# Group statistics limited to the channel blocks at hand, DMA queues redistributed, and the last output block stored in pieces

A Trainium2 kernel in Tile, reviewed for correctness before it was run.

## The reference

~~~python
import numpy as np
import jax
import jax.numpy as jnp
def _softmax(x, axis=-1):
    return jax.nn.softmax(x, axis=axis)
def _gelu(x):
    return jax.nn.gelu(x, approximate=True)
def _silu(x):
    return jax.nn.silu(x)
def _sigmoid(x):
    return jax.nn.sigmoid(x)
def _layernorm(x, axis=-1, eps=1e-5):
    m = jnp.mean(x, axis=axis, keepdims=True)
    v = jnp.var(x, axis=axis, keepdims=True)
    return (x - m) / jnp.sqrt(v + eps)
def _scatter_add(tgt, idx, src, axis=0):
    return tgt.at[idx].add(src)
def _segment_sum(src, seg, n):
    return jax.ops.segment_sum(src, seg, n)
kernel_name = 'mk_conv_preact_d2_conv_nchw384_dd8255'
def setup_inputs(seed: int = 0):
    np.random.seed(seed)
    _w = jnp.asarray
    def _rec_inputs():
        import jax
        import jax.numpy as jnp
        _gk = jax.random.key(seed)
        x = -0.0003483 + 1 * jax.random.normal(jax.random.fold_in(_gk, 1), (1, 384, 192, 192), jnp.float32)
        return x
    x = _rec_inputs()
    def _L0_conv_setup():
        import jax, jax.numpy as jnp
        import numpy as np
        from jax import lax
        DIM = 384
        HEADS = 8
        DS = 2
        def _topk_softmax(attn, kk):
            idx = lax.top_k(attn, kk)[1]
            mask = jax.nn.one_hot(idx, attn.shape[-1], dtype=attn.dtype).sum(-2)
            return jax.nn.softmax(jnp.where(mask > 0, attn, -jnp.inf), axis=-1)
        key = jax.random.key(seed)
        ks = jax.random.split(key, 6)
        d = DIM
        x = jax.random.normal(ks[0], (1, d, 192, 192), jnp.float32)
        w_qkv = jax.random.normal(ks[1], (3 * d, d), jnp.float32) * 0.02
        b_qkv = jnp.zeros((3 * d,), jnp.float32)
        w_dw = jax.random.normal(ks[2], (3 * d, 1, 3, 3), jnp.float32) * 0.1
        b_dw = jnp.zeros((3 * d,), jnp.float32)
        w_proj = jax.random.normal(ks[3], (d, d), jnp.float32) * 0.02
        b_proj = jnp.zeros((d,), jnp.float32)
        temperature = jnp.ones((HEADS, 1, 1), jnp.float32)
        a1 = jnp.array([0.2], jnp.float32)
        a2 = jnp.array([0.2], jnp.float32)
        a3 = jnp.array([0.2], jnp.float32)
        a4 = jnp.array([0.2], jnp.float32)
        return {'x': x, 'w_qkv': w_qkv, 'b_qkv': b_qkv, 'w_dw': w_dw, 'b_dw': b_dw, 'w_proj': w_proj, 'b_proj': b_proj, 'temperature': temperature, 'a1': a1, 'a2': a2, 'a3': a3, 'a4': a4}
    _L0_conv_all = _L0_conv_setup()
    _L0_conv_in = {k: v for k, v in _L0_conv_all.items() if k in ('w_qkv', 'b_qkv', 'w_dw', 'b_dw', 'w_proj', 'b_proj', 'temperature', 'a1', 'a2', 'a3', 'a4', )}
    del _L0_conv_all
    def _L1_conv_setup():
        import jax, jax.numpy as jnp
        import numpy as np
        from jax import lax
        C = 384
        EPS = 1e-05
        BRANCHES = [(5, 1), (7, 1), (5, 2), (3, 3), (3, 4), (3, 5)]
        def dwconv(x, w, dilation):
            k = w.shape[-1]
            pad = (dilation * (k - 1) + 1) // 2
            return lax.conv_general_dilated(x, w, window_strides=(1, 1), padding=[(pad, pad), (pad, pad)], rhs_dilation=(dilation, dilation), dimension_numbers=('NCHW', 'OIHW', 'NCHW'), feature_group_count=C)
        def bn_apply(y, bn):
            gamma, beta, mean, var = (bn[0], bn[1], bn[2], bn[3])
            scale = gamma * lax.rsqrt(var + EPS)
            shift = beta - mean * scale
            return y * scale[None, :, None, None] + shift[None, :, None, None]
        key = jax.random.key(seed)
        ks = jax.random.split(key, 16)
        inp = {}
        inp['x'] = jax.random.normal(ks[0], (16, C, 64, 64), dtype=jnp.float32)
        inp['w0'] = jax.random.normal(ks[1], (C, 1, 13, 13), dtype=jnp.float32) * 0.05
        for i, (k, _r) in enumerate(BRANCHES):
            inp[f'w{i + 1}'] = jax.random.normal(ks[2 + i], (C, 1, k, k), dtype=jnp.float32) * 0.05
        for i in range(7):
            inp[f'bn{i}'] = jax.random.uniform(ks[8 + i], (4, C), dtype=jnp.float32, minval=0.05, maxval=1.0)
        return inp
    _L1_conv_all = _L1_conv_setup()
    _L1_conv_in = {k: v for k, v in _L1_conv_all.items() if k in ('w0', 'w1', 'w2', 'w3', 'w4', 'w5', 'w6', 'bn0', 'bn1', 'bn2', 'bn3', 'bn4', 'bn5', 'bn6', )}
    del _L1_conv_all
    return {
        "x": x,
        "L0_conv_w_qkv": _L0_conv_in["w_qkv"],
        "L0_conv_b_qkv": _L0_conv_in["b_qkv"],
        "L0_conv_w_dw": _L0_conv_in["w_dw"],
        "L0_conv_b_dw": _L0_conv_in["b_dw"],
        "L0_conv_w_proj": _L0_conv_in["w_proj"],
        "L0_conv_b_proj": _L0_conv_in["b_proj"],
        "L0_conv_temperature": _L0_conv_in["temperature"],
        "L0_conv_a1": _L0_conv_in["a1"],
        "L0_conv_a2": _L0_conv_in["a2"],
        "L0_conv_a3": _L0_conv_in["a3"],
        "L0_conv_a4": _L0_conv_in["a4"],
        "L1_conv_w0": _L1_conv_in["w0"],
        "L1_conv_w1": _L1_conv_in["w1"],
        "L1_conv_w2": _L1_conv_in["w2"],
        "L1_conv_w3": _L1_conv_in["w3"],
        "L1_conv_w4": _L1_conv_in["w4"],
        "L1_conv_w5": _L1_conv_in["w5"],
        "L1_conv_w6": _L1_conv_in["w6"],
        "L1_conv_bn0": _L1_conv_in["bn0"],
        "L1_conv_bn1": _L1_conv_in["bn1"],
        "L1_conv_bn2": _L1_conv_in["bn2"],
        "L1_conv_bn3": _L1_conv_in["bn3"],
        "L1_conv_bn4": _L1_conv_in["bn4"],
        "L1_conv_bn5": _L1_conv_in["bn5"],
        "L1_conv_bn6": _L1_conv_in["bn6"],
    }
def reference(x, L0_conv_w_qkv, L0_conv_b_qkv, L0_conv_w_dw, L0_conv_b_dw, L0_conv_w_proj, L0_conv_b_proj, L0_conv_temperature, L0_conv_a1, L0_conv_a2, L0_conv_a3, L0_conv_a4, L1_conv_w0, L1_conv_w1, L1_conv_w2, L1_conv_w3, L1_conv_w4, L1_conv_w5, L1_conv_w6, L1_conv_bn0, L1_conv_bn1, L1_conv_bn2, L1_conv_bn3, L1_conv_bn4, L1_conv_bn5, L1_conv_bn6):
    import jax
    import jax.numpy as jnp
    def _L0_conv_ref(x, w_qkv, b_qkv, w_dw, b_dw, w_proj, b_proj, temperature, a1, a2, a3, a4):
        import jax, jax.numpy as jnp
        import numpy as np
        from jax import lax
        DIM = 384
        HEADS = 8
        DS = 2
        def _topk_softmax(attn, kk):
            idx = lax.top_k(attn, kk)[1]
            mask = jax.nn.one_hot(idx, attn.shape[-1], dtype=attn.dtype).sum(-2)
            return jax.nn.softmax(jnp.where(mask > 0, attn, -jnp.inf), axis=-1)
        b, c, h, w = x.shape
        qkv = jnp.einsum('bchw,oc->bohw', x, w_qkv) + b_qkv[None, :, None, None]
        hs, ws = (h // DS, w // DS)
        qkv = qkv.reshape(b, 3 * c, hs, DS, ws, DS).max(axis=(3, 5))
        qkv = lax.conv_general_dilated(qkv, w_dw, (1, 1), 'SAME', feature_group_count=3 * c, dimension_numbers=('NCHW', 'OIHW', 'NCHW'))
        qkv = qkv + b_dw[None, :, None, None]
        q, k, v = jnp.split(qkv, 3, axis=1)
        hw = hs * ws
        C = c // HEADS
        q = q.reshape(b, HEADS, C, hw)
        k = k.reshape(b, HEADS, C, hw)
        v = v.reshape(b, HEADS, C, hw)
        q = q / jnp.clip(jnp.linalg.norm(q, axis=-1, keepdims=True), 1e-12)
        k = k / jnp.clip(jnp.linalg.norm(k, axis=-1, keepdims=True), 1e-12)
        attn = jnp.einsum('bhcn,bhdn->bhcd', q, k) * temperature[None]
        out = _topk_softmax(attn, C // 2) @ v * a1 + _topk_softmax(attn, C * 2 // 3) @ v * a2 + _topk_softmax(attn, C * 3 // 4) @ v * a3 + _topk_softmax(attn, C * 4 // 5) @ v * a4
        out = out.reshape(b, c, hs, ws)
        out = jax.nn.gelu(out, approximate=False)
        out = jnp.repeat(jnp.repeat(out, DS, axis=2), DS, axis=3)
        out = jnp.einsum('bchw,oc->bohw', out, w_proj) + b_proj[None, :, None, None]
        return out
    def _L1_conv_ref(x, w0, w1, w2, w3, w4, w5, w6, bn0, bn1, bn2, bn3, bn4, bn5, bn6):
        import jax, jax.numpy as jnp
        import numpy as np
        from jax import lax
        C = 384
        EPS = 1e-05
        BRANCHES = [(5, 1), (7, 1), (5, 2), (3, 3), (3, 4), (3, 5)]
        def dwconv(x, w, dilation):
            k = w.shape[-1]
            pad = (dilation * (k - 1) + 1) // 2
            return lax.conv_general_dilated(x, w, window_strides=(1, 1), padding=[(pad, pad), (pad, pad)], rhs_dilation=(dilation, dilation), dimension_numbers=('NCHW', 'OIHW', 'NCHW'), feature_group_count=C)
        def bn_apply(y, bn):
            gamma, beta, mean, var = (bn[0], bn[1], bn[2], bn[3])
            scale = gamma * lax.rsqrt(var + EPS)
            shift = beta - mean * scale
            return y * scale[None, :, None, None] + shift[None, :, None, None]
        out = bn_apply(dwconv(x, w0, 1), bn0)
        ws = (w1, w2, w3, w4, w5, w6)
        bns = (bn1, bn2, bn3, bn4, bn5, bn6)
        for (k, r), w, bn in zip(BRANCHES, ws, bns):
            out = out + bn_apply(dwconv(x, w, r), bn)
        return out
    def _gn(v, G=32, eps=1e-5):
        B_, C_, H_, W_ = v.shape
        g = v.reshape(B_, G, C_ // G, H_, W_)
        m = jnp.mean(g, axis=(2, 3, 4), keepdims=True)
        s = jnp.var(g, axis=(2, 3, 4), keepdims=True)
        return ((g - m) / jnp.sqrt(s + eps)).reshape(v.shape)
    def _ln_c(v, eps=1e-6):
        m = jnp.mean(v, axis=1, keepdims=True)
        s = jnp.var(v, axis=1, keepdims=True)
        return (v - m) / jnp.sqrt(s + eps)
    def _ln_t(v, eps=1e-5):
        m = jnp.mean(v, axis=-1, keepdims=True)
        s = jnp.var(v, axis=-1, keepdims=True)
        return (v - m) / jnp.sqrt(s + eps)
    def _to_tokens(v):
        B_, C_, H_, W_ = v.shape
        return v.reshape(B_, C_, H_ * W_).transpose(0, 2, 1)
    def _from_tokens(t, like):
        B_, C_, H_, W_ = like.shape
        return t.transpose(0, 2, 1).reshape(B_, C_, H_, W_)
    x = x + _L0_conv_ref(_gn(x), L0_conv_w_qkv, L0_conv_b_qkv, L0_conv_w_dw, L0_conv_b_dw, L0_conv_w_proj, L0_conv_b_proj, L0_conv_temperature, L0_conv_a1, L0_conv_a2, L0_conv_a3, L0_conv_a4)
    x = x + _L1_conv_ref(_gn(x), L1_conv_w0, L1_conv_w1, L1_conv_w2, L1_conv_w3, L1_conv_w4, L1_conv_w5, L1_conv_w6, L1_conv_bn0, L1_conv_bn1, L1_conv_bn2, L1_conv_bn3, L1_conv_bn4, L1_conv_bn5, L1_conv_bn6)
    return x
~~~

## The kernel before

This version passed the check below.

Parts that the change does not touch are left out, as marked.

~~~python
from contextlib import ExitStack
import concourse.bass as bass
import concourse.tile as tile
from concourse import mybir
from concourse._compat import with_exitstack
F32 = mybir.dt.float32
AF = mybir.ActivationFunctionType
ALU = mybir.AluOpType
AX = mybir.AxisListType
PSUM = bass.MemoryType.PSUM
DRAM = bass.MemoryType.DRAM
P = 128
C = 384
NJ = C // P
H = W = 192
HW = H * W
HS = WS = 96
NG = 32
HEADS = 8
CH = C // HEADS
NPR = HEADS // 2
KEEP = (CH // 2, CH * 2 // 3, CH * 3 // 4, CH * 4 // 5)
BRANCHES = ((5, 1), (7, 1), (5, 2), (3, 3), (3, 4), (3, 5))
K0 = 13
PAD = K0 // 2
NS = 112
UQ = 4
MR = H // UQ
BR, BC = 8, 16
NT, NBQ = H // BR, W // BC
NQ = MR + 3
NGR = 5
CC = 8
NE = 4
ME = MR // NE
TE = NT // NE
WP = W + 16
ZS = 24 * BC
AV_BLOCKS = [
# ... lines 40 to 50 left out
def tile_attn_then_large_kernel_conv(ctx: ExitStack, tc: tile.TileContext, a: dict, out: bass.AP):
    nc = tc.nc
    x = a["x"]
    const = ctx.enter_context(tc.tile_pool(name="const", bufs=1))
    dram = ctx.enter_context(tc.tile_pool(name="dram", bufs=1, space=DRAM))
    sums = dram.tile([C, HS * WS], F32, name="sums")
    pds = [dram.tile([2, P, HS // 2 * WS], F32, name=f"pd{j}") for j in range(NJ)]
    zds = [dram.tile([P, UQ * 32, ZS], F32, name=f"zd{j}") for j in range(NJ)]
    KX = BC - 1 + K0 + 32 - K0
    wfd = dram.tile([C, KX * K0], F32, name="wfd")
    ident = const.tile([P, P], F32, name="ident")
    nc.sync.dma_start(out=ident, in_=a["ident"])
    gm = const.tile([P, NJ, NG], F32, name="gm")
    nc.sync.dma_start(out=gm, in_=a["gm"].rearrange("(j p) g -> p j g", p=P))
    gmt = const.tile([NG, C], F32, name="gmt")
    nc.sync.dma_start(out=gmt, in_=a["gmt"])
    shift = const.tile([P, NJ], F32, name="shift")
    def rsqrt(pool, v, eps, name, least=None):
        shape = list(v.shape)
        ve = pool.tile(shape, F32, name=f"{name}_ve")
        if least is None:
            nc.vector.tensor_scalar(ve, v, eps, None, ALU.add)
        else:
            nc.vector.tensor_scalar(ve, v, least, None, ALU.max)
        sd = pool.tile(shape, F32, name=f"{name}_sd")
        nc.scalar.activation(sd, ve, AF.Sqrt)
        r = pool.tile(shape, F32, name=f"{name}_r")
        nc.vector.reciprocal(r, sd)
        t = pool.tile(shape, F32, name=f"{name}_t")
        nc.vector.tensor_mul(t, r, r)
        nc.vector.tensor_mul(t, t, ve)
        nc.vector.tensor_scalar(t, t, -0.5, 1.5, ALU.mult, ALU.add)
        nc.vector.tensor_mul(r, r, t)
        return r
    def group_stats(pool, psum, mv, name):
        ps = psum.tile([NG, 1], F32, tag="gs", name=f"{name}_ps")
        for j in range(NJ):
            nc.tensor.matmul(ps, lhsT=gm[:, j, :], rhs=mv[:, j, 0:1], start=(j == 0), stop=(j == NJ - 1))
        mean = pool.tile([NG, 1], F32, name=f"{name}_mean")
        nc.vector.tensor_copy(mean, ps)
        yield
        yield
        pb = psum.tile([P, NJ, 1], F32, tag="gs", name=f"{name}_pb")
        for j in range(NJ):
            nc.tensor.matmul(pb[:, j], lhsT=gmt[:, j * P : (j + 1) * P], rhs=mean, start=True, stop=True)
        s = pool.tile([P, NJ, 1], F32, name=f"{name}_s")
        nc.vector.tensor_sub(s, mv[:, :, 0:1], pb)
        nc.vector.tensor_mul(s, s, s)
        nc.vector.tensor_add(s, s, mv[:, :, 1:2])
        yield
        yield
        pv = psum.tile([NG, 1], F32, tag="gs", name=f"{name}_pv")
        for j in range(NJ):
            nc.tensor.matmul(pv, lhsT=gm[:, j, :], rhs=s[:, j], start=(j == 0), stop=(j == NJ - 1))
        var = pool.tile([NG, 1], F32, name=f"{name}_var")
        nc.vector.tensor_copy(var, pv)
        r = rsqrt(pool, var, 1e-5, name)
        sb = pool.tile([NG, 2], F32, name=f"{name}_sb")
        nc.vector.tensor_copy(sb[:, 0:1], r)
        nc.vector.scalar_tensor_tensor(sb[:, 1:2], mean, -1.0, r, ALU.mult, ALU.mult)
        yield
        yield
        pc = psum.tile([P, NJ, 2], F32, tag="gs", name=f"{name}_pc")
        for j in range(NJ):
            nc.tensor.matmul(pc[:, j], lhsT=gmt[:, j * P : (j + 1) * P], rhs=sb, start=True, stop=True)
        return pc
    def in_one(gen):
        while True:
# ... lines 119 to 122 left out
    R = 4
    NB = HS // R
    SR = 2
    ctx_x = ExitStack()
    ax = ctx_x.enter_context(tc.tile_pool(name="ax", bufs=4, side="right"))
    xts = {}
    def load(B, sb):
        row0 = (B % NB * R + sb * SR) * 2
        xt = ax.tile([P, NJ, 2 * SR * W], F32, tag="xt", name=f"xt_{B}_{sb}")
        nc.sync.dma_start(
            out=xt,
            in_=x[:, row0 * W : (row0 + 2 * SR) * W].rearrange("(j p) n -> p j n", p=P),
        )
        xts[B, sb] = xt
    gn0 = const.tile([P, NJ, 2], F32, name="gn0")
    mv0 = const.tile([P, NJ, 2], F32, name="mv0")
    with (
        tc.tile_pool(name="s1", bufs=1) as s1,
        tc.tile_pool(name="sx", bufs=10) as sx,
        tc.tile_pool(name="s_ps", bufs=2, space=PSUM) as s_ps,
        tc.manual_schedule(),
    ):
# ... lines 145 to 147 left out
        FX = 2 * R * 2 * W
        FB = 1536
        NX = (HW - FX) // FB
        NS0 = 2 * 2 * 2
        stats = s1.tile([P, NJ, NS0 + NX * (FB // 512), 6], F32, name="stats")
        bn = s1.tile([P, NJ, 4, 7], F32, name="bn")
        nc.gpsimd.dma_start(
            out=bn.rearrange("p j q i -> p j (q i)"), in_=a["bn"].rearrange("(j p) s -> p j s", p=P)
        )
        wf = s1.tile([P, NJ, KX, K0], F32, name="wf")
        nc.gpsimd.memset(wf, 0.0)
        wbs = []
        for i, (k, _) in enumerate(((K0, 1),) + BRANCHES):
            wb = s1.tile([P, NJ, k, k], F32, name=f"wb{i}")
            nc.gpsimd.dma_start(
                out=wb.rearrange("p j a b -> p j (a b)"), in_=a[f"w{i}"].rearrange("(j p) s -> p j s", p=P)
            )
            wbs.append(wb)
        xss = []
        def load_block(n):
            j, b = divmod(n, NX)
            xt = sx.tile([P, FB], F32, name=f"xs_{n}", tag="xs")
            eng = nc.sync if n % 2 == 0 else nc.scalar
            eng.dma_start(out=xt, in_=x[j * P : (j + 1) * P, FX + b * FB : FX + (b + 1) * FB])
            xss.append(xt)
        for n in range(10):
            load_block(n)
        scale = rsqrt(s1, bn[:, :, 3, :], 1e-5, "bn")
        nc.vector.tensor_mul(scale, scale, bn[:, :, 0, :])
        sh = s1.tile([P, NJ, 7], F32, name="sh")
        nc.vector.tensor_mul(sh, bn[:, :, 2, :], scale)
        nc.vector.tensor_sub(sh, bn[:, :, 1, :], sh)
        nc.vector.tensor_reduce(shift, sh, AX.X, ALU.add)
        c0 = BC - 1
        for j in range(NJ):
            nc.gpsimd.tensor_scalar(wf[:, j, c0 : c0 + K0, :], wbs[0][:, j], scale[:, j, 0:1], None, ALU.mult)
            for i, (k, r) in enumerate(BRANCHES):
                o = PAD - r * (k - 1) // 2
                n = r * (k - 1) + 1
                zv = wf[:, j, c0 + o : c0 + o + n : r, o : o + n : r]
                wb = wbs[i + 1][:, j]
                nc.gpsimd.tensor_scalar(wb, wb, scale[:, j, i + 1 : i + 2], None, ALU.mult)
                nc.gpsimd.tensor_add(zv, zv, wb)
        nc.gpsimd.dma_start(
            out=wfd.rearrange("(j p) s -> p j s", p=P), in_=wf.rearrange("p j x y -> p j (x y)")
        )
# ... lines 194 to 198 left out
        for n in range(NJ * NX):
# ... lines 200 to 203 left out
            if n + 10 < NJ * NX:
                load_block(n + 10)
            if b == NX - 1:
                nc.vector.bn_aggr(mv0[:, j, :], stats[:, j].rearrange("p n s -> p (n s)"))
        nc.vector.tensor_copy(gn0, in_one(group_stats(s1, s_ps, mv0, "g0")))
    mv1 = const.tile([P, NJ, 2], F32, name="mv1")
    pre = const.tile([P, NJ, 2], F32, name="pre")
    bpj = const.tile([P, NJ], F32, name="bpj")
    quarter = const.tile([P, NJ], F32, name="quarter")
    ctx_l1 = ExitStack()
    with ExitStack() as ctx_v:
        vpool = ctx_v.enter_context(tc.tile_pool(name="vpool", bufs=1))
        NM = 3 * NJ
        P2 = 2 * CH
        NEG = -(2.0**127)
        v = vpool.tile([P, NJ, HS, WS], F32, name="v")
        ssq = vpool.tile([P, 2 * NJ, NB], F32, name="ssq")
        bd = vpool.tile([P, NJ, C], F32, name="bd")
        ctx_a, ctx_qk = ExitStack(), ExitStack()
        gps = ctx_a.enter_context(tc.tile_pool(name="gram", bufs=1, space=PSUM))
        gram = gps.tile([2 * CH, NPR, 2 * CH], F32, name="gram")
        a2 = ctx_a.enter_context(tc.tile_pool(name="a2", bufs=1))
        aw = ctx_a.enter_context(tc.tile_pool(name="aw", bufs=1))
        qkvps = ctx_a.enter_context(tc.tile_pool(name="qkvps", bufs=2, space=PSUM))
        a1 = ctx_qk.enter_context(tc.tile_pool(name="a1", bufs=1))
        trps = ctx_qk.enter_context(tc.tile_pool(name="trps", bufs=2, space=PSUM))
        jps = ctx_qk.enter_context(tc.tile_pool(name="jps", bufs=1, space=PSUM))
        wqk = a1.tile([P, NJ, 2 * C], F32, name="wqk")
        wv = a2.tile([P, NJ, C], F32, name="wv")
        wqkv = a["wqkvT"].rearrange("(j p) o -> p j o", p=P)
        nc.sync.dma_start(out=wqk, in_=wqkv[:, :, : 2 * C])
        nc.sync.dma_start(out=wv, in_=wqkv[:, :, 2 * C :])
        bq = a2.tile([P, NM], F32, name="bq")
        nc.scalar.dma_start(out=bq, in_=a["b_qkv"])
        wd = a2.tile([P, NM, 9], F32, name="wd")
        nc.scalar.dma_start(out=wd, in_=a["w_dw"].rearrange("(m p) t -> p m t", p=P))
        bdw = a2.tile([P, NM], F32, name="bdw")
        nc.scalar.dma_start(out=bdw, in_=a["b_dw"])
        free = v.rearrange("p j h w -> p (j h w)")
        ZQ = 32 * NJ // NB
        gap = free[:, 3 * ZQ * K0 * BC : 3 * ZQ * K0 * BC + 7 * BC]
        nc.gpsimd.memset(gap, 0.0)
        def clear(n):
            j, n = divmod(n, 2 * UQ)
            u, below = divmod(n, 2)
            o, k = ((4 + u + K0) * BC, 7 - u) if below else (0, 4 + u)
            zd = zds[j]
            nc.gpsimd.dma_start(
                out=bass.AP(
                    zd.tensor, zd.offset + u * 32 * ZS + o, [[UQ * 32 * ZS, P], [ZS, 32], [1, k * BC]]
                ),
                in_=gap[:, : k * BC].unsqueeze(1).to_broadcast([P, 32, k * BC]),
            )
        pool_t = []
        for m in range(NM):
            pt = (a1 if m < 2 * NJ else a2).tile([P, R + 2, WS + 2], F32, name=f"pooled{m}")
# ... lines 260 to 268 left out
        def add_up(B, sb, j):
# ... lines 270 to 272 left out
            t = aw.tile([P, SR, WS], F32, tag="sum", name="sum", bufs=2)
# ... lines 274 to 280 left out
        def project(B, m, sb):
            ps = qkvps.tile([P, SR, 512], F32, tag="qkv", name="qkv")
# ... lines 283 to 294 left out
        def pool(m, sb, ps):
            mx = aw.tile([P, SR, WS], F32, tag="mx", name="mx", bufs=2)
# ... lines 297 to 306 left out
        def begin(b, m):
# ... lines 308 to 311 left out
            else:
                acc = a1.tile([P, R + 1, WS], F32, name=f"acc_{b}_{m}", tag="acc", bufs=8)
# ... lines 314 to 335 left out
        def end(b, m):
            if m < 2 * NJ:
                na = rows(b)[2]
                junk = jps.tile([P, R + 1, WS], F32, name=f"junk_{b}_{m}", tag="junk")
# ... lines 340 to 345 left out
        def turn(b, i):
            n = min(P, rows(b)[2] * WS - i * P)
            qk = []
            for s in range(2):
                ps = trps.tile([P, C], F32, tag="tr", name="tr")
# ... lines 351 to 353 left out
                t = a1.tile([P, C], F32, tag=f"qk{s}", name=f"qk{s}")
# ... lines 355 to 357 left out
        def chunks(b):
            return -(-rows(b)[2] * WS // P)
        def add_gram(qk, n, first, last):
            for pr in range(NPR):
                cols = slice(pr * 2 * CH, (pr + 1) * 2 * CH)
# ... lines 363 to 396 left out
        def attend(c1, c_ps):
            half = c1.tile([P2, 2], F32, name="half")
            nc.sync.dma_start(out=half, in_=a["half"])
            shid = c1.tile([P, 3 * P], F32, name="shid")
            nc.sync.dma_start(out=shid, in_=a["shid"])
            temp = c1.tile([P2, NPR], F32, name="temp")
# ... lines 403 to 408 left out
            gain = c1.tile([P2, len(KEEP)], F32, name="gain")
# ... lines 410 to 412 left out
            wide = c1.tile([P2, NPR, C], F32, name="wide")
            nc.gpsimd.memset(wide, 0.0)
            some = [c1.tile([P2, NPR, 8], F32, name=f"some{n}") for n in range(2)]
# ... lines 416 to 418 left out
            ss = c1.tile([P, 2 * NJ], F32, name="ss")
# ... lines 420 to 422 left out
            rn = c1.tile([P, 2 * NJ], F32, name="rn")
# ... lines 424 to 426 left out
            t = c1.tile([P, 2 * NJ], F32, name="rnt")
# ... lines 428 to 433 left out
            rb = c1.tile([P, NJ, P2], F32, name="rb")
# ... lines 435 to 437 left out
            rkp = c_ps.tile([P2, C], F32, name="rkp", tag="att")
            for j in range(NJ):
                nc.tensor.matmul(rkp[:, j * P : (j + 1) * P], lhsT=rb[:, j], rhs=ident, start=True, stop=True)
            rqp = c_ps.tile([P2, NPR], F32, name="rqp", tag="att")
# ... lines 442 to 452 left out
            rk = c1.tile([P2, NPR, P2], F32, name="rk")
            nc.scalar.copy(rk.rearrange("p a b -> p (a b)"), rkp)
            yield
            rqt = c1.tile([P2, NPR], F32, name="rqt")
            nc.vector.tensor_copy(rqt, rqp)
            gs = c1.tile([P2, NPR, P2], F32, name="gs")
            nc.vector.tensor_mul(gs, gram, rk)
            yield
            s = c1.tile([P2, NPR, CH], F32, name="s")
# ... lines 462 to 468 left out
            mx = c1.tile([P2, NPR], F32, name="mxs")
            nc.vector.tensor_reduce(mx, s, AX.X, ALU.max)
            e = c1.tile([P2, NPR, CH], F32, name="e")
# ... lines 472 to 474 left out
            at = c1.tile([P2, NPR, CH], F32, name="at")
            def soft(i, left):
                me = c1.tile([P2, NPR, CH], F32, name=f"me{i}")
                nc.vector.scalar_tensor_tensor(me, left, NEG, e, ALU.is_equal, ALU.mult)
                zs = c1.tile([P2, NPR], F32, name=f"zs{i}")
# ... lines 480 to 491 left out
            top = c1.tile([P2, NPR, 8], F32, name="top")
            for i, kk in enumerate(KEEP):
                while taken < kk:
                    n = min(8, kk - taken)
                    rest = c1.tile([P2, NPR, CH], F32, name=f"left{i}_{taken}")
# ... lines 497 to 512 left out
            for j in range(NJ):
                bp = c_ps.tile([P, C], F32, name=f"bdp{j}", tag="att")
# ... lines 515 to 525 left out
        late = {}
        def at(step, f, *args):
            late.setdefault(step, []).append((f, args))
        turned = []
# ... lines 530 to 534 left out
        def begin_attention():
            ctx_qk.close()
            c1 = ctx_qk.enter_context(tc.tile_pool(name="c1", bufs=1))
            c_ps = ctx_qk.enter_context(tc.tile_pool(name="c_ps", bufs=2, space=PSUM))
# ... lines 539 to 587 left out
        RB = 4
        NBK = RB * WS
        NBB = HS // RB
        b2 = ctx_v.enter_context(tc.tile_pool(name="b2", bufs=1))
        wp = b2.tile([P, NJ, C], F32, name="wp")
        nc.sync.dma_start(out=wp, in_=a["wprojT"].rearrange("(j p) o -> p j o", p=P))
        with (
            tc.tile_pool(name="b1", bufs=1) as b1,
            tc.tile_pool(name="bx", bufs=3) as bx,
            tc.tile_pool(name="b1_ps", bufs=2, space=PSUM) as b1_ps,
        ):
            nc.sync.dma_start(out=bpj, in_=a["b_proj"])
            stats = b1.tile([P, NJ, NBB, 6], F32, name="stats_s")
            def load_sums(b):
                sm = bx.tile([P, NJ, NBK], F32, tag="sm", name=f"sm_{b}")
# ... lines 603 to 606 left out
            with tc.manual_schedule():
                sms = [load_sums(b) for b in range(2)]
                for b in range(NBB):
# ... lines 610 to 612 left out
                    for i in range(NJ):
                        ps = b1_ps.tile([P, NBK], F32, tag=f"av{i}", name="av")
                        js = AV_BLOCKS[i]
                        for j in js:
                            nc.tensor.matmul(
                                ps,
                                lhsT=bd[:, j, i * P : (i + 1) * P],
                                rhs=v[:, j, b * RB : (b + 1) * RB, :].rearrange("p r w -> p (r w)"),
                                start=(j == js[0]),
                                stop=(j == js[-1]),
                            )
                        pss.append(ps)
                    for i in range(NJ):
                        nc.scalar.activation(
# ... lines 627 to 631 left out
            mvs = b1.tile([P, NJ, 2], F32, name="mvs")
            for j in range(NJ):
                nc.vector.bn_aggr(mvs[:, j, :], stats[:, j].rearrange("p n s -> p (n s)"))
            t = b1.tile([P, NJ], F32, name="t")
            nc.vector.reciprocal(t, gn0[:, :, 0])
            nc.vector.tensor_scalar(quarter, t, 0.25, None, ALU.mult)
            nc.vector.tensor_mul(t, t, gn0[:, :, 1])
            nc.vector.tensor_sub(pre[:, :, 0], bpj, t)
            nc.vector.tensor_mul(t, mvs[:, :, 1], quarter)
            nc.vector.tensor_mul(t, t, quarter)
            nc.vector.tensor_sub(pre[:, :, 1], mv0[:, :, 1], t)
            nc.vector.memset(mv1, 1.0)
        NK = C // CC
        KK = P // CC
        l1 = ctx_l1.enter_context(tc.tile_pool(name="l1", bufs=1, side="right"))
        l1a = ctx_l1.enter_context(tc.tile_pool(name="l1a", bufs=1, side="right"))
        d1 = ctx_l1.enter_context(tc.tile_pool(name="d1", bufs=1, side="right"))
        d_ps = ctx_l1.enter_context(tc.tile_pool(name="d_ps", bufs=1, space=PSUM))
        l_ps = ctx_l1.enter_context(tc.tile_pool(name="l_ps", bufs=4, space=PSUM))
        par = l1.tile([P, KK, NJ, 2], F32, name="par")
        edge = l1.tile([P, 2, KK, NJ, 2], F32, name="edge")
        cb = l1.tile([P, C], F32, name="cb")
        xn, xp = [], []
        def patches(pool, i):
            t = pool.tile([P, ME + 1, WP], F32, name=f"xn{i}")
            nc.gpsimd.memset(t[:, :, :PAD], 0.0)
            nc.gpsimd.memset(t[:, :, PAD + W :], 0.0)
            xn.append(t)
            t = pool.tile([P, CC, NQ, NBQ], F32, name=f"xp{i}")
            nc.gpsimd.memset(t[:, :, 0], 0.0)
            nc.gpsimd.memset(t[:, :, NQ - 1], 0.0)
            xp.append(t)
        def xn_of(k):
            return xn[max(0, k - 1) % 2]
        patches(l1, 0)
        mask = l1.tile([P, UQ, BC], F32, name="mask")
        nc.vector.tensor_copy(mask, ident.rearrange("p (u c) -> p u c", u=UQ)[:, :, PAD : PAD + BC])
        sdb = l1.tile([P, C], F32, name="sdb")
        inside = d1.tile([P, 2], F32, name="inside")
        nc.vector.tensor_reduce(inside[:, 0:1], ident.rearrange("p (a e) -> p e a", e=NE)[:, 1:NE], AX.XY, ALU.add)
        nc.vector.memset(inside[:, 1:2], 1.0)
        nc.vector.memset(inside[64:P, 0:1], 1.0)
        nc.vector.memset(inside[64:P, 1:2], 0.0)
        idv = ident.rearrange("p (k c) -> p k c", c=CC)
        of = d1.tile([P, KK], F32, name="of")
        nc.vector.tensor_reduce(of, idv, AX.X, ALU.add)
        nth = d1.tile([P, CC], F32, name="nth")
        nc.vector.tensor_reduce(nth, ident.rearrange("p (k c) -> p c k", c=CC), AX.X, ALU.add)
        spread = d1.tile([P, UQ, CC, NE], F32, name="spread")
        nc.vector.tensor_copy(
            spread, bass.AP(nth.tensor, nth.offset, [list(nth.ap[0]), [0, UQ], list(nth.ap[1]), [0, NE]])
        )
        def derive(i, stats):
            mvt = d1.tile([P, 2], F32, name="mvt", tag="mvt")
            nc.vector.bn_aggr(mvt, stats[:, i].rearrange("p n s -> p (n s)"))
            nc.vector.tensor_add(mv1[:, i], mvt, pre[:, i])
            yield
            yield
            pc = yield from group_stats(d1, d_ps, mv1, f"g1_{i}")
            chp = d1.tile([P, NJ, 2], F32, name="chp", tag="chp")
            nc.vector.tensor_copy(chp, pc)
            sd = d1.tile([P, NJ], F32, name="sd", tag="sd")
            nc.vector.reciprocal(sd, chp[:, :, 0])
            mean = d1.tile([P, NJ], F32, name="mean", tag="mean")
            nc.vector.tensor_mul(mean, chp[:, :, 1], sd)
            nc.vector.tensor_sub(mean, shift, mean)
            yield
            j0 = max(0, i - 1)
            nj = i + 1 - j0
            dd = d1.tile([P, KK, nj * 2], F32, name="dd", tag="dd")
            nc.vector.tensor_mul(
                dd,
                of.unsqueeze(2).to_broadcast([P, KK, nj * 2]),
                chp[:, j0 : i + 1].rearrange("p j s -> p (j s)").unsqueeze(1).to_broadcast([P, KK, nj * 2]),
            )
            sv = d1.tile([P, 2, nj, P], F32, name="sv", tag="sv")
            for q, t in enumerate((mean, sd)):
                nc.gpsimd.tensor_copy(sv[:, q], t[:, j0 : i + 1].unsqueeze(2).to_broadcast([P, nj, P]))
            yield
            yield
            pp = d_ps.tile([P, KK, nj * 2], F32, tag="gs", name=f"pp{i}")
            nc.tensor.matmul(
                pp.rearrange("p k s -> p (k s)"),
                lhsT=spread.rearrange("p u c e -> p (u c e)"),
                rhs=dd.rearrange("p k s -> p (k s)"),
                start=True,
                stop=True,
            )
            yield
            ps = d_ps.tile([P, 2, nj, P], F32, tag="gs", name=f"shp{i}")
            nc.vector.tensor_copy(par[:, :, j0 : i + 1], pp.rearrange("p k (j s) -> p k j s", s=2))
            for q in range(2):
                nc.vector.tensor_scalar(
                    edge[:, q, :, j0 : i + 1], par[:, :, j0 : i + 1], inside[:, q : q + 1], None, ALU.mult
                )
            yield
            for q in range(2):
                for n in range(nj):
                    nc.tensor.matmul(ps[:, q, n], lhsT=sv[:, q, n], rhs=ident, start=True, stop=True)
            yield
            for q, t in enumerate((cb, sdb)):
                nc.vector.tensor_copy(t[:, j0 * P : (i + 1) * P], ps[:, q].rearrange("p n c -> p (n c)"))
        raws, ups, taps = {}, {}, {}
        pools = {}
        def rotate(kind, k, turn, shape, n):
            pool, bufs = (l1a, 1) if turn % n == 0 else (pools["more"], n - 1)
            return pool.tile(shape, F32, tag=kind, name=f"{kind}_{k}", bufs=bufs)
        def load_rows(k):
            raw = raws[k] = rotate("raw", k, max(0, k - 1), [P, ME + 1, W], 3)
            up = ups[k] = rotate("up", k, max(0, k - 1), [P, ME + 1, WS], 2)
            if k == 0:
                nc.gpsimd.memset(raw[:, 0:1], 0.0)
            if k == NK - 1:
                nc.gpsimd.memset(raw[:, ME : ME + 1], 0.0)
            j, kk = divmod(k, KK)
            pd = pds[j]
            for u in range(UQ):
                o = x.offset + k * CC * HW + (u - 2) * W
                rows = ME * UQ * W
                if k == 0 and u < 2:
                    parts = ((0, 32, 1, ME + 1), (1, 32, 0, 1))
                elif k == NK - 1 and u >= 2:
                    parts = ((0, 32, 0, ME), (0, 31, ME, ME + 1))
                else:
                    parts = ((0, 32, 0, ME + 1),)
                for p0, p1, m0, m1 in parts:
                    nc.sync.dma_start(
                        out=raw[u * 32 + p0 : u * 32 + p1, m0:m1],
                        in_=bass.AP(
                            x.tensor, o + p0 * rows + m0 * UQ * W, [[rows, p1 - p0], [UQ * W, m1 - m0], [1, W]]
                        ),
                    )
                par_u, back = (1, 1) if u < 2 else (0, 0)
                nc.sync.dma_start(
                    out=up[u * 32 : (u + 1) * 32].rearrange("p m w -> p (m w)"),
                    in_=bass.AP(
                        pd.tensor,
                        pd.offset + ((par_u * P + kk * CC) * (HS // 2) - back) * WS,
                        [[ME * WS, CC * NE], [1, (ME + 1) * WS]],
                    ),
                )
                yield
        def load_taps(k):
            wt = taps[k] = rotate("wt", k, k, [P, CC, ZS], 3)
            j, kk = divmod(k, KK)
            nc.sync.dma_start(out=wt, in_=zds[j][kk * CC : (kk + 1) * CC].rearrange("c p z -> p c z"))
        def patch(k):
            for c in range(CC):
                cc = k * CC + c
                w = taps[k][:, c, 10 * BC : 14 * BC]
                nc.vector.scalar_tensor_tensor(
                    w, mask.rearrange("p u x -> p (u x)"), sdb[:, cc : cc + 1], w, ALU.mult, ALU.add
                )
        def residual(k, n=ME + 1):
            for m0 in range(0, ME + 1, n):
                m1 = min(m0 + n, ME + 1)
                rv = raws[k][:, m0:m1].rearrange("p m (w x) -> p (m w) x", x=2)
                uv = ups[k][:, m0:m1].rearrange("p m w -> p (m w)")
                nc.gpsimd.tensor_add(rv, rv, uv.unsqueeze(2).to_broadcast([P, (m1 - m0) * WS, 2]))
                yield
        def normalize1(k, i):
            j, kk = divmod(k, KK)
            raw, t = raws[k], xn_of(k)
            m0, m1, pr = ((1, ME, par), (0, 1, edge[:, 0]), (ME, ME + 1, edge[:, 1]))[i]
            nc.scalar.activation(
                t[:, m0:m1, PAD : PAD + W],
                raw[:, m0:m1],
                AF.Identity,
                bias=pr[:, kk, j, 1:2],
                scale=pr[:, kk, j, 0:1],
            )
        def arrange(k, n=ME):
            t, d = xn_of(k), xp[k % 2]
            for s0, n in [(ME, 1)] + [(g, n) for g in range(0, ME, n)]:
                row = t[:, s0, :]
                at = d[:, :, 1 + s0, :]
                nc.vector.transpose(
                    bass.AP(
                        at.tensor,
                        at.offset,
                        [list(at.ap[0]), [NBQ, n], [1, NBQ], [NQ * NBQ, CC], [ME * NBQ, NE]],
                    ),
                    bass.AP(row.tensor, row.offset, [list(row.ap[0]), [WP, n], [BC, NBQ], [1, 32]]),
                )
                yield
        def convolve(k, c, co):
            wt, d = taps[k], xp[k % 2]
            ps = l_ps.tile([P, NT, NBQ], F32, tag="conv", name="conv")
            for g in range(NGR):
                o = (NGR - 1 - g) * UQ * BC
                nc.tensor.matmul(
                    ps,
                    lhsT=wt[:, c, o : o + P],
                    rhs=d[:, c, g : g + 2 * NT - 1 : 2, :],
                    start=(g == 0),
                    stop=(g == NGR - 1),
                )
            cc = k * CC + c
            nc.scalar.activation(co[:, c], ps, AF.Identity, bias=cb[:, cc : cc + 1])
        def finish(k, co, lo):
            o = lo.tile([P, TE, 2, W], F32, tag="o", name=f"o_{k}")
            at, of = o[:, 0], co[:, :, 0, :]
            nc.vector.transpose(
                bass.AP(at.tensor, at.offset, [list(at.ap[0]), [2 * W, TE], [BC, NBQ], [W, 2], [1, BC]]),
                bass.AP(
                    of.tensor,
                    of.offset,
                    [list(of.ap[0]), [NBQ, TE], [1, NBQ], [NT * NBQ, CC], [TE * NBQ, NE]],
                ),
            )
            for u in range(UQ):
                nc.gpsimd.dma_start(
                    out=bass.AP(
                        out.tensor,
                        out.offset + k * CC * HW + 2 * u * W,
                        [[ME * UQ * W, CC * NE], [BR * W, TE], [1, 2 * W]],
                    ),
                    in_=o[u * 32 : (u + 1) * 32].rearrange("p t y w -> p t (y w)"),
                )
        def all_of(gen):
            for _ in gen:
                pass
        running = []
        def advance():
            for g in list(running):
                if next(g, running) is running:
                    running.remove(g)
        with (
            tc.tile_pool(name="by", bufs=3) as by,
            tc.tile_pool(name="b2_ps", bufs=3, space=PSUM) as b2_ps,
        ):
            stats1 = l1.tile([P, NJ, NBB, 6], F32, name="stats_t")
            with tc.manual_schedule():
                smj = {}
                def load_sum(n):
                    i, b = divmod(n, NBB)
                    smj[n] = by.tile([P, NBK], F32, tag="smj", name=f"smj_{n}", bufs=5)
                    nc.sync.dma_start(out=smj[n], in_=sums[i * P : (i + 1) * P, b * NBK : (b + 1) * NBK])
                for n in range(4):
                    load_sum(n)
                for n in range(NJ * NBB):
# ... lines 873 to 875 left out
                    if b == 0 and i > 0:
                        running.append(derive(i - 1, stats1))
                    advance()
                    ps = b2_ps.tile([P, NBK], F32, tag="pj", name="pj")
                    for j in range(NJ):
                        nc.tensor.matmul(
                            ps,
                            lhsT=wp[:, j, i * P : (i + 1) * P],
                            rhs=v[:, j, b * RB : (b + 1) * RB, :].rearrange("p r w -> p (r w)"),
# ... lines 885 to 887 left out
                    pj = by.tile([P, 2, RB // 2, WS], F32, tag="pjs", name="pjs")
                    nc.scalar.activation(
                        pj.rearrange("p y r w -> p r y w"),
                        ps.rearrange("p (r y w) -> p r y w", y=2, w=WS),
                        AF.Identity,
                        bias=bpj[:, i : i + 1],
                    )
                    t = by.tile([P, NBK], F32, tag="cell", name="cell", bufs=1)
                    nc.vector.scalar_tensor_tensor(t, smj.pop(n), quarter[:, i : i + 1], ps, ALU.mult, ALU.add)
                    nc.vector.bn_stats(stats1[:, i, b, :], t)
                    pd = pds[i]
                    nc.scalar.dma_start(
                        out=bass.AP(
                            pd.tensor,
                            pd.offset + b * NBK // 2,
                            [[HS // 2 * WS, P], [P * HS // 2 * WS, 2], [1, NBK // 2]],
                        ),
                        in_=pj.rearrange("p y r w -> p y (r w)"),
                    )
                    if n == NBB + 4:
                        running.append(load_rows(0))
                    if n == NBB + 9:
                        load_taps(0)
                    if n == NBB + 13:
                        running.append(residual(0, 3))
                    if n == NBB + 20:
                        assert not running
                        patch(0)
                        for q in range(3):
                            normalize1(0, q)
                        first = arrange(0, 1)
                    if n > NBB + 20 and n % 3 < 2:
                        next(first, None)
                    if n == NBB + 22:
                        running.append(load_rows(1))
                    if n == 2 * NBB + 12:
                        running.append(residual(1, 3))
                    if n == 3 * NBB - 4:
                        assert next(first, first) is first
                    if n >= 3 * NBB - 4 and n < 3 * NBB - 1:
                        normalize1(1, n - (3 * NBB - 4))
                while running:
                    advance()
                running.append(derive(NJ - 1, stats1))
                advance()
    with (
        tc.tile_pool(name="l2", bufs=1) as l2,
        tc.tile_pool(name="more", bufs=1) as more,
        tc.tile_pool(name="lo", bufs=2) as lo,
    ):
        pools["more"] = more
        with tc.manual_schedule():
            load_taps(1)
            patches(l2, 1)
            all_of(load_rows(2))
            last = None
            for k in range(NK):
                if k + 3 < NK:
                    all_of(load_rows(k + 3))
                if k + 2 < NK:
                    load_taps(k + 2)
                    all_of(residual(k + 2))
                co = lo.tile([P, CC, NT, NBQ], F32, tag="co", name=f"co_{k}")
                for c in range(CC):
                    convolve(k, c, co)
                    if c == CC - 2:
                        advance()
                    if c == 0:
                        if k + 1 < NK:
                            all_of(arrange(k + 1))
                            patch(k + 1)
                        if last is not None:
                            finish(k - 1, last, lo)
                    n = c - (CC - 3 if k == 0 else 3)
                    if 0 <= n < 3 and k + 2 < NK:
                        normalize1(k + 2, n)
                last = co
            finish(NK - 1, last, lo)
    ctx_l1.close()
def kernel(**inputs):
    import numpy as np
    import concourse.bacc as bacc
    from concourse.bass_utils import run_bass_kernel_spmd
    def get(name):
        return np.asarray(inputs[name])
    arrays = {"x": get("x").reshape(C, HW)}
    arrays["wqkvT"] = get("L0_conv_w_qkv").T
    arrays["b_qkv"] = get("L0_conv_b_qkv").reshape(3 * NJ, P).T
# ... lines 976 to 986 left out
    arrays["ident"] = np.eye(P, dtype=f)
    group = np.arange(C)[:, None] // (C // NG) == np.arange(NG)[None, :]
    arrays["gm"] = group.astype(f) / f(C // NG)
    arrays["gmt"] = group.T.astype(f)
    arrays["half"] = np.repeat(np.eye(2, dtype=f), CH, axis=0)
# ... lines 992 to 1000 left out
    for name, v in arrays.items():
        aps[name] = nc.dram_tensor(f"in_{name}", v.shape, mybir.dt.from_np(v.dtype), kind="ExternalInput").ap()
    out = nc.dram_tensor("out_0", (C, H, W), F32, kind="ExternalOutput").ap()
# ... lines 1004 to 1008 left out
~~~

## The change

`group_stats` takes a range of channel blocks, so each `derive(i)` runs its matmuls and vector work only on the blocks whose coefficients it will write. The first row and tap loads of the convolution move to the GpSimd queue, away from the sync queue that streams the sums. The batch-norm folding is issued before the first ten x blocks, and the last `finish` is split into three pieces over three queues so that the tail store overlaps its transposes.

~~~diff
--- before.py
+++ after.py
@@ -81,28 +81,29 @@
         nc.vector.tensor_mul(t, t, ve)
         nc.vector.tensor_scalar(t, t, -0.5, 1.5, ALU.mult, ALU.add)
         nc.vector.tensor_mul(r, r, t)
         return r
-    def group_stats(pool, psum, mv, name):
+    def group_stats(pool, psum, mv, name, js=range(NJ)):
+        own = slice(js[0], js[-1] + 1)
         ps = psum.tile([NG, 1], F32, tag="gs", name=f"{name}_ps")
-        for j in range(NJ):
-            nc.tensor.matmul(ps, lhsT=gm[:, j, :], rhs=mv[:, j, 0:1], start=(j == 0), stop=(j == NJ - 1))
+        for j in js:
+            nc.tensor.matmul(ps, lhsT=gm[:, j, :], rhs=mv[:, j, 0:1], start=(j == js[0]), stop=(j == js[-1]))
         mean = pool.tile([NG, 1], F32, name=f"{name}_mean")
         nc.vector.tensor_copy(mean, ps)
         yield
         yield
         pb = psum.tile([P, NJ, 1], F32, tag="gs", name=f"{name}_pb")
-        for j in range(NJ):
+        for j in js:
             nc.tensor.matmul(pb[:, j], lhsT=gmt[:, j * P : (j + 1) * P], rhs=mean, start=True, stop=True)
         s = pool.tile([P, NJ, 1], F32, name=f"{name}_s")
-        nc.vector.tensor_sub(s, mv[:, :, 0:1], pb)
-        nc.vector.tensor_mul(s, s, s)
-        nc.vector.tensor_add(s, s, mv[:, :, 1:2])
+        nc.vector.tensor_sub(s[:, own], mv[:, own, 0:1], pb[:, own])
+        nc.vector.tensor_mul(s[:, own], s[:, own], s[:, own])
+        nc.vector.tensor_add(s[:, own], s[:, own], mv[:, own, 1:2])
         yield
         yield
         pv = psum.tile([NG, 1], F32, tag="gs", name=f"{name}_pv")
-        for j in range(NJ):
-            nc.tensor.matmul(pv, lhsT=gm[:, j, :], rhs=s[:, j], start=(j == 0), stop=(j == NJ - 1))
+        for j in js:
+            nc.tensor.matmul(pv, lhsT=gm[:, j, :], rhs=s[:, j], start=(j == js[0]), stop=(j == js[-1]))
         var = pool.tile([NG, 1], F32, name=f"{name}_var")
         nc.vector.tensor_copy(var, pv)
         r = rsqrt(pool, var, 1e-5, name)
         sb = pool.tile([NG, 2], F32, name=f"{name}_sb")
@@ -110,9 +111,9 @@
         nc.vector.scalar_tensor_tensor(sb[:, 1:2], mean, -1.0, r, ALU.mult, ALU.mult)
         yield
         yield
         pc = psum.tile([P, NJ, 2], F32, tag="gs", name=f"{name}_pc")
-        for j in range(NJ):
+        for j in js:
             nc.tensor.matmul(pc[:, j], lhsT=gmt[:, j * P : (j + 1) * P], rhs=sb, start=True, stop=True)
         return pc
     def in_one(gen):
         while True:
@@ -169,16 +170,16 @@
             xt = sx.tile([P, FB], F32, name=f"xs_{n}", tag="xs")
             eng = nc.sync if n % 2 == 0 else nc.scalar
             eng.dma_start(out=xt, in_=x[j * P : (j + 1) * P, FX + b * FB : FX + (b + 1) * FB])
             xss.append(xt)
-        for n in range(10):
-            load_block(n)
         scale = rsqrt(s1, bn[:, :, 3, :], 1e-5, "bn")
         nc.vector.tensor_mul(scale, scale, bn[:, :, 0, :])
         sh = s1.tile([P, NJ, 7], F32, name="sh")
         nc.vector.tensor_mul(sh, bn[:, :, 2, :], scale)
         nc.vector.tensor_sub(sh, bn[:, :, 1, :], sh)
         nc.vector.tensor_reduce(shift, sh, AX.X, ALU.add)
+        for n in range(10):
+            load_block(n)
         c0 = BC - 1
         for j in range(NJ):
             nc.gpsimd.tensor_scalar(wf[:, j, c0 : c0 + K0, :], wbs[0][:, j], scale[:, j, 0:1], None, ALU.mult)
             for i, (k, r) in enumerate(BRANCHES):
@@ -686,28 +687,29 @@
             nc.vector.bn_aggr(mvt, stats[:, i].rearrange("p n s -> p (n s)"))
             nc.vector.tensor_add(mv1[:, i], mvt, pre[:, i])
             yield
             yield
-            pc = yield from group_stats(d1, d_ps, mv1, f"g1_{i}")
-            chp = d1.tile([P, NJ, 2], F32, name="chp", tag="chp")
-            nc.vector.tensor_copy(chp, pc)
-            sd = d1.tile([P, NJ], F32, name="sd", tag="sd")
-            nc.vector.reciprocal(sd, chp[:, :, 0])
-            mean = d1.tile([P, NJ], F32, name="mean", tag="mean")
-            nc.vector.tensor_mul(mean, chp[:, :, 1], sd)
-            nc.vector.tensor_sub(mean, shift, mean)
-            yield
             j0 = max(0, i - 1)
             nj = i + 1 - j0
+            own = slice(j0, i + 1)
+            pc = yield from group_stats(d1, d_ps, mv1, f"g1_{i}", range(j0, i + 1))
+            chp = d1.tile([P, nj, 2], F32, name="chp", tag="chp")
+            nc.vector.tensor_copy(chp, pc[:, own])
+            sd = d1.tile([P, nj], F32, name="sd", tag="sd")
+            nc.vector.reciprocal(sd, chp[:, :, 0])
+            mean = d1.tile([P, nj], F32, name="mean", tag="mean")
+            nc.vector.tensor_mul(mean, chp[:, :, 1], sd)
+            nc.vector.tensor_sub(mean, shift[:, own], mean)
+            yield
             dd = d1.tile([P, KK, nj * 2], F32, name="dd", tag="dd")
             nc.vector.tensor_mul(
                 dd,
                 of.unsqueeze(2).to_broadcast([P, KK, nj * 2]),
-                chp[:, j0 : i + 1].rearrange("p j s -> p (j s)").unsqueeze(1).to_broadcast([P, KK, nj * 2]),
+                chp.rearrange("p j s -> p (j s)").unsqueeze(1).to_broadcast([P, KK, nj * 2]),
             )
             sv = d1.tile([P, 2, nj, P], F32, name="sv", tag="sv")
             for q, t in enumerate((mean, sd)):
-                nc.gpsimd.tensor_copy(sv[:, q], t[:, j0 : i + 1].unsqueeze(2).to_broadcast([P, nj, P]))
+                nc.gpsimd.tensor_copy(sv[:, q], t.unsqueeze(2).to_broadcast([P, nj, P]))
             yield
             yield
             pp = d_ps.tile([P, KK, nj * 2], F32, tag="gs", name=f"pp{i}")
             nc.tensor.matmul(
@@ -718,12 +720,12 @@
                 stop=True,
             )
             yield
             ps = d_ps.tile([P, 2, nj, P], F32, tag="gs", name=f"shp{i}")
-            nc.vector.tensor_copy(par[:, :, j0 : i + 1], pp.rearrange("p k (j s) -> p k j s", s=2))
+            nc.vector.tensor_copy(par[:, :, own], pp.rearrange("p k (j s) -> p k j s", s=2))
             for q in range(2):
                 nc.vector.tensor_scalar(
-                    edge[:, q, :, j0 : i + 1], par[:, :, j0 : i + 1], inside[:, q : q + 1], None, ALU.mult
+                    edge[:, q, :, own], par[:, :, own], inside[:, q : q + 1], None, ALU.mult
                 )
             yield
             for q in range(2):
                 for n in range(nj):
@@ -735,9 +737,9 @@
         pools = {}
         def rotate(kind, k, turn, shape, n):
             pool, bufs = (l1a, 1) if turn % n == 0 else (pools["more"], n - 1)
             return pool.tile(shape, F32, tag=kind, name=f"{kind}_{k}", bufs=bufs)
-        def load_rows(k):
+        def load_rows(k, eng=nc.sync):
             raw = raws[k] = rotate("raw", k, max(0, k - 1), [P, ME + 1, W], 3)
             up = ups[k] = rotate("up", k, max(0, k - 1), [P, ME + 1, WS], 2)
             if k == 0:
                 nc.gpsimd.memset(raw[:, 0:1], 0.0)
@@ -754,28 +756,28 @@
                     parts = ((0, 32, 0, ME), (0, 31, ME, ME + 1))
                 else:
                     parts = ((0, 32, 0, ME + 1),)
                 for p0, p1, m0, m1 in parts:
-                    nc.sync.dma_start(
+                    eng.dma_start(
                         out=raw[u * 32 + p0 : u * 32 + p1, m0:m1],
                         in_=bass.AP(
                             x.tensor, o + p0 * rows + m0 * UQ * W, [[rows, p1 - p0], [UQ * W, m1 - m0], [1, W]]
                         ),
                     )
                 par_u, back = (1, 1) if u < 2 else (0, 0)
-                nc.sync.dma_start(
+                eng.dma_start(
                     out=up[u * 32 : (u + 1) * 32].rearrange("p m w -> p (m w)"),
                     in_=bass.AP(
                         pd.tensor,
                         pd.offset + ((par_u * P + kk * CC) * (HS // 2) - back) * WS,
                         [[ME * WS, CC * NE], [1, (ME + 1) * WS]],
                     ),
                 )
                 yield
-        def load_taps(k):
+        def load_taps(k, eng=nc.sync):
             wt = taps[k] = rotate("wt", k, k, [P, CC, ZS], 3)
             j, kk = divmod(k, KK)
-            nc.sync.dma_start(out=wt, in_=zds[j][kk * CC : (kk + 1) * CC].rearrange("c p z -> p c z"))
+            eng.dma_start(out=wt, in_=zds[j][kk * CC : (kk + 1) * CC].rearrange("c p z -> p c z"))
         def patch(k):
             for c in range(CC):
                 cc = k * CC + c
                 w = taps[k][:, c, 10 * BC : 14 * BC]
@@ -827,28 +829,29 @@
                     stop=(g == NGR - 1),
                 )
             cc = k * CC + c
             nc.scalar.activation(co[:, c], ps, AF.Identity, bias=cb[:, cc : cc + 1])
-        def finish(k, co, lo):
+        def finish(k, co, lo, n=TE, engines=(nc.gpsimd,)):
             o = lo.tile([P, TE, 2, W], F32, tag="o", name=f"o_{k}")
-            at, of = o[:, 0], co[:, :, 0, :]
-            nc.vector.transpose(
-                bass.AP(at.tensor, at.offset, [list(at.ap[0]), [2 * W, TE], [BC, NBQ], [W, 2], [1, BC]]),
-                bass.AP(
-                    of.tensor,
-                    of.offset,
-                    [list(of.ap[0]), [NBQ, TE], [1, NBQ], [NT * NBQ, CC], [TE * NBQ, NE]],
-                ),
-            )
-            for u in range(UQ):
-                nc.gpsimd.dma_start(
-                    out=bass.AP(
-                        out.tensor,
-                        out.offset + k * CC * HW + 2 * u * W,
-                        [[ME * UQ * W, CC * NE], [BR * W, TE], [1, 2 * W]],
+            for t0 in range(0, TE, n):
+                at, of = o[:, t0], co[:, :, t0, :]
+                nc.vector.transpose(
+                    bass.AP(at.tensor, at.offset, [list(at.ap[0]), [2 * W, n], [BC, NBQ], [W, 2], [1, BC]]),
+                    bass.AP(
+                        of.tensor,
+                        of.offset,
+                        [list(of.ap[0]), [NBQ, n], [1, NBQ], [NT * NBQ, CC], [TE * NBQ, NE]],
                     ),
-                    in_=o[u * 32 : (u + 1) * 32].rearrange("p t y w -> p t (y w)"),
-                )
+                )
+                for u in range(UQ):
+                    engines[u % len(engines)].dma_start(
+                        out=bass.AP(
+                            out.tensor,
+                            out.offset + k * CC * HW + (2 * u + t0 * BR) * W,
+                            [[ME * UQ * W, CC * NE], [BR * W, n], [1, 2 * W]],
+                        ),
+                        in_=o[u * 32 : (u + 1) * 32, t0 : t0 + n].rearrange("p t y w -> p t (y w)"),
+                    )
         def all_of(gen):
             for _ in gen:
                 pass
         running = []
@@ -904,11 +907,11 @@
                         ),
                         in_=pj.rearrange("p y r w -> p y (r w)"),
                     )
                     if n == NBB + 4:
-                        running.append(load_rows(0))
+                        running.append(load_rows(0, nc.gpsimd))
                     if n == NBB + 9:
-                        load_taps(0)
+                        load_taps(0, nc.gpsimd)
                     if n == NBB + 13:
                         running.append(residual(0, 3))
                     if n == NBB + 20:
                         assert not running
@@ -918,9 +921,9 @@
                         first = arrange(0, 1)
                     if n > NBB + 20 and n % 3 < 2:
                         next(first, None)
                     if n == NBB + 22:
-                        running.append(load_rows(1))
+                        running.append(load_rows(1, nc.gpsimd))
                     if n == 2 * NBB + 12:
                         running.append(residual(1, 3))
                     if n == 3 * NBB - 4:
                         assert next(first, first) is first
@@ -961,9 +964,9 @@
                     n = c - (CC - 3 if k == 0 else 3)
                     if 0 <= n < 3 and k + 2 < NK:
                         normalize1(k + 2, n)
                 last = co
-            finish(NK - 1, last, lo)
+            finish(NK - 1, last, lo, 2, (nc.sync, nc.scalar, nc.gpsimd, nc.sync))
     ctx_l1.close()
 def kernel(**inputs):
     import numpy as np
     import concourse.bacc as bacc
~~~

## The check

The check is the build for the chip, then a run in the instruction-level simulator with its race detector on. The run must end, and the outputs must be finite and agree with the reference within bounds. The ways it can end:

A. it passes
B. a data race: two accesses to the same memory (SBUF, PSUM or DRAM) that nothing orders, a PSUM bank conflict among them
C. a semaphore race: a wait that different increments can meet, or an increment or clear that is not ordered with a wait and can change what the wait sees
D. deadlock or hang: instructions wait on each other for ever, whether the build finds the cycle, the simulator stops, or the run times out
E. NaN or inf turns up in an output or on the way
F. wrong values: finite, but they differ from the reference by more than the check allows
G. a read of memory that was never written or still holds another tile's data, or an access out of bounds
H. the build refuses the kernel: no space, an operand or instruction that the hardware rules do not allow, or a check of the builder such as low-precision accumulation
I. the chip stops the program with an error

## The review, before the run

**Least trusted: the block range given to `group_stats` by `derive`.**

There are 384 channels in 32 groups, so a group is 12 channels. A block is 128 channels, and 128/12 is not whole, so two groups straddle blocks. Group 10 is channels 120–131 (blocks 0 and 1), and group 21 is channels 252–263 (blocks 1 and 2).

`gm` holds 1/12 per member, so a group mean is right only if every block holding a member is summed.

- `derive(0)`: js = {0}. Group 10 is partial, and par block 0 is rewritten later.
- `derive(1)`: js = {0,1}. Group 10 is complete and group 21 partial. Blocks 0 and 1 are written.
- `derive(2)`: `j0 = max(0, i - 1)` = 1, so js = {1,2}. Group 21 is now complete, but group 10 gets only channels 128–131. The old code summed all three blocks, and block 0 of `mv1` was final by then.

`derive(2)` writes `par[:, :, own]` and `edge` with own = slice(1, 3), and `cb`/`sdb` from column `j0 * P` = 128. It therefore overwrites the good group 10 coefficients of channels 128–131. The mean becomes a third of the four-channel mean. The variance becomes about a third of the true one, so the scale is about √3 too large.

**Are the bad values used?** `derive(2)` gets one step after the projection loop and one per trip k at `c == CC - 2`. Counting yields, the `par`/`edge` copy is in step 13 (trip k = 11) and the `cb`/`sdb` copy in step 15 (trip k = 13).

Channels 128–135 are k = 16. `normalize1(16)` runs in trip 14, `patch(16)` in trip 15 and `convolve(16)` in trip 16, all later. The second residual branch of channels 128–131 is then about 73 % too large over all 192×192 pixels. That branch is of the same order as x, so the error is a few tenths or more on 4 of 384 channels, far beyond rounding. The values stay finite.

**Other places, found safe**

- Uninitialised reads: `s`, `pb` and `pc` are written for js and read only through `own`; `gn0` still uses the default range of all three blocks. `chp`, `sd` and `mean` are now nj wide and indexed from zero consistently.
- NaN: groups with no member in js have variance 0, and the 1e-5 keeps the root and reciprocal finite. Their `gmt` entries for the blocks in use are 0.
- PSUM: `start=(j == js[0])` and `stop=(j == js[-1])` bound each accumulation. The "gs" tiles keep their order and sizes.
- Slots: tags "chp", "sd" and "mean" take the largest shape, which does not exceed the old one.
- `load_rows(0/1, nc.gpsimd)`: the `raw` and `up` slots of k = 0 and 1 are shared (turn 0 for both). The k = 1 load at NBB+22 follows `normalize1(0)` at NBB+20, which follows `residual(0)`, earlier on GpSimd. No cycle arises, and Tile orders the slot reuse and the reads of `pds` and `zds`.
- Step counts: `derive(0)` ends at NBB+14 and `residual(0, 3)` at NBB+19, so `assert not running` at NBB+20 holds.
- SWDGE size: at most 32×13 = 416 row runs per raw load and 128×8 = 1024 per tap load.
- Moved `load_block` loop: it depends on nothing in the folding. ScalarE runs one Sqrt before its DMA issues, with no cycle.
- `finish(..., 2, ...)`: TE = 6 gives t0 = 0, 2, 4. Source offset t0·NBQ, destination `o[:, t0]` and DRAM offset `(2 * u + t0 * BR) * W` agree with the old strides. The pieces are disjoint, and the default n = TE reproduces the old call.

**Chances:** A 4 %, B 1 %, C 0.5 %, D 1 %, E 0.5 %, F 91 %, G 1 %, H 0.7 %, I 0.3 %.

Forecast: F.

## The result

The version gave wrong values.

~~~text
output 0 (1, 384, 192, 192): relative error 3.435e-02 (under 2e-2 is asked for); farthest at (0, 129, 27, 107): 8.122267723083496 for 4.967876434326172
~~~

## The repair

A later version passed the same check. Against the failing version:

~~~diff
--- before.py
+++ after.py
@@ -685,19 +685,19 @@
         def derive(i, stats):
             mvt = d1.tile([P, 2], F32, name="mvt", tag="mvt")
             nc.vector.bn_aggr(mvt, stats[:, i].rearrange("p n s -> p (n s)"))
             nc.vector.tensor_add(mv1[:, i], mvt, pre[:, i])
             yield
             yield
             j0 = max(0, i - 1)
             nj = i + 1 - j0
             own = slice(j0, i + 1)
-            pc = yield from group_stats(d1, d_ps, mv1, f"g1_{i}", range(j0, i + 1))
+            pc = yield from group_stats(d1, d_ps, mv1, f"g1_{i}", range(i + 1))
             chp = d1.tile([P, nj, 2], F32, name="chp", tag="chp")
             nc.vector.tensor_copy(chp, pc[:, own])
             sd = d1.tile([P, nj], F32, name="sd", tag="sd")
             nc.vector.reciprocal(sd, chp[:, :, 0])
             mean = d1.tile([P, nj], F32, name="mean", tag="mean")
             nc.vector.tensor_mul(mean, chp[:, :, 1], sd)
             nc.vector.tensor_sub(mean, shift[:, own], mean)
             yield
             dd = d1.tile([P, KK, nj * 2], F32, name="dd", tag="dd")
~~~

## Why

**The fault.** `derive` uses one range for two purposes that need different ranges. `j0 = max(0, i - 1)` starts the range of blocks, `j0` to i, whose coefficients are rewritten. The previous block has to be included because a group can straddle the border. The change passes the same range to the sums: `pc = yield from group_stats(d1, d_ps, mv1, f"g1_{i}", range(j0, i + 1))`. A sum over a group needs every block that holds one of its members.

A group has 384 / 32 = 12 channels and a block has 128. Group 10 is channels 120–131: eight in block 0 and four in block 1. Group 21 is channels 252–263, across blocks 1 and 2.

**The arithmetic in `derive(2)`.** There `js` is {1, 2}. Group 21 is complete, but group 10 gets only channels 128–131. The entries of `gm` are still 1/12, from `group.astype(f) / f(C // NG)`.

- The mean of group 10 becomes a third of the mean of those four channels.
- The sum over `s` has four terms instead of twelve, so the variance is roughly a third of the true one.
- After `rsqrt` the scale is roughly √3 = 1.73 times too large.

`derive(1)`, with `js` = {0, 1}, had computed group 10 correctly. `derive(2)` then writes `par[:, :, own]`, `edge`, `cb` and `sdb` for blocks 1 and 2, which replaces the good values of channels 128–131. Channels 120–127 keep theirs, because block 0 is not rewritten.

**Timing.** `derive(2)` takes step 1 after the projection loop, then one step per trip of the convolution loop. Its `par`/`edge` copy is step 13 (trip 11) and its `cb`/`sdb` copy is step 15 (trip 13). Channels 128–135 are k = 16: they are normalised in trip 14, patched in trip 15 and convolved in trip 16. All three use the overwritten values.

**The message.** The residual x itself survives, because the centre tap adds `sdb` (the reciprocal of the same wrong scale) and `cb` adds back the same wrong mean. Only the convolution part of the branch is scaled, by about 1.73. The farthest element is in channel 129, one of the four channels predicted. An excess of 8.12 − 4.97 = 3.15 would follow from a convolution part near 4.3 at that point. That figure is an inference and was not run.

**The repair.** It changes only the range handed to `group_stats`, to `range(i + 1)`. Every block that is final by then is summed, while `own` in `derive` still limits the coefficients taken from `pc` and rewritten to blocks `j0` to i. `derive(0)` and `derive(1)` sum the same blocks as before. Only `derive(2)` changes, from {1, 2} to {0, 1, 2}, so group 10 is whole. `mv1[:, 0]` was already final, written by `derive(0)`. This cures the fault.

The rest of the change stayed as it was and passed: the GpSimd queue for the first row and tap loads, the moved `load_block` loop, the narrowed `chp`, `sd` and `mean`, and the split `finish`. None of it caused the error.

**Not settled.** The message names one element and one overall error. It does not list channels 128, 130 and 131, nor give the exact factor.

## On a chip

Yes. Four channels would come out wrong on a chip too, with no error raised, because the fault lies in which blocks are summed and not in timing or a checker's rule. This rests on the code; no run on a chip is shown.

## The review in hindsight

The review named the cause, the group, the four channels and the letter. The deciding step was to divide 128 by 12, find that group 10 spans channels 120–131, and then ask, for each `derive(i)`, both which blocks it sums and which it writes. That showed `derive(2)` overwriting a correct result with a partial one.

Counting the generator's steps against the trips of k confirmed that the bad values are in place before k = 16 uses them. The reported element in channel 129 falls in the predicted range.

One statement was loose: "The second residual branch of channels 128–131 is then about 73 % too large". The constant `shift` from the folded batch norms enters through `cb` and is not scaled. The convolution part of the branch is what is scaled; the wrong mean also shifts it, by an amount that was not measured.

## What to carry to other kernels

When a reduction is narrowed to a part of its input, keep the range that is summed apart from the range that is written. The value a result holds when it is used needs every contributor to its sum. Where the group size does not divide the block size (here 12 and 128), list the groups that straddle each border and check, for the last call that writes each result before its use, that all their blocks are summed. Pay most attention to a later call that rewrites results an earlier call had right.
